# A change to a kernel

A Trainium2 kernel in Tile for eight cores. Each change is traced through the code before it is run; then its result is given, and at the end why.

## The inputs

From the reference program:

~~~python
kernel_name = 'mk_seq_postln_d1_jaxref_r4_942cfd'
~~~

The reference program's inputs, by name, type and shape, before any split over the cores:

~~~text
L0_attn_x: bfloat16 [4, 2048, 256]
L0_attn_sin: bfloat16 [1369, 16]
L0_attn_cos: bfloat16 [1369, 16]
L0_attn_w_qkv: bfloat16 [256, 768]
L0_attn_b_qkv: bfloat16 [768]
L0_attn_w_proj: bfloat16 [256, 256]
L0_attn_b_proj: bfloat16 [256]
L0_ffn_w_gate: bfloat16 [704, 256]
L0_ffn_w_up: bfloat16 [704, 256]
L0_ffn_w_down: bfloat16 [256, 704]
~~~

## The kernel

This version passes the check below.

~~~python
import concourse.bass as bass
import concourse.tile as tile
from concourse import mybir
from concourse.masks import make_identity
F32 = mybir.dt.float32
BF16 = mybir.dt.bfloat16
I32 = mybir.dt.int32
ALU = mybir.AluOpType
ACTF = mybir.ActivationFunctionType
AX = mybir.AxisListType
N_TOK, C, H, DH = 2048, 256, 16, 16
N_ROPE = 1369
PREFIX = N_TOK - N_ROPE
OWN = N_TOK // 2
INTER = 704
GROUP = [list(range(8))]
ALL = ("core_a", "core_b", "hbm")
def input_shard_spec():
    return {
        "L0_attn_x": (("core_a", "core_b"), None, None),
        "L0_ffn_w_gate": (ALL, None),
        "L0_ffn_w_up": (ALL, None),
        "L0_ffn_w_down": (ALL, None),
    }
def kernel(tc, ins, outs):
    nc = tc.nc
    x = ins["L0_attn_x"]
    cos, sin = ins["L0_attn_cos"], ins["L0_attn_sin"]
    w_qkv, b_qkv = ins["L0_attn_w_qkv"], ins["L0_attn_b_qkv"]
    w_proj, b_proj = ins["L0_attn_w_proj"], ins["L0_attn_b_proj"]
    w_gate, w_up, w_down = ins["L0_ffn_w_gate"], ins["L0_ffn_w_up"], ins["L0_ffn_w_down"]
    out = outs[0]
    V, S, G, T, SY = nc.vector, nc.scalar, nc.gpsimd, nc.tensor, nc.sync
    from contextlib import ExitStack
    with ExitStack() as es:
        pool = lambda **k: es.enter_context(tc.tile_pool(**k))
        cst = pool(name="cst", bufs=1)
        dram = pool(name="dram", bufs=1, space=bass.MemoryType.DRAM)
        wk = pool(name="wk", bufs=3)
        pP = pool(name="pP", bufs=15)
        psS = es.enter_context(tc.psum_pool(name="psS", bufs=3))
        psO = es.enter_context(tc.psum_pool(name="psO", bufs=1))
        psM = es.enter_context(tc.psum_pool(name="psM", bufs=1))
        pid = SY.partition_id()
        half = pid % 2
        vpid = V.partition_id()
        vhalf = vpid % 2
        es.enter_context(tc.manual_schedule())
        csn = cst.tile([128, 2, 16, DH], BF16, name="csn")
        p0, j0 = PREFIX // 16, PREFIX % 16
        for i in range(2):
            V.memset(csn[0 : p0 + 1, i], 1.0 - i)
        xn = cst.tile([128, 16, C], BF16, name="xn")
        xv = x[0, :, :].rearrange("(p j) c -> p j c", j=16)
        wqkv = cst.tile([128, 2, 3 * C], BF16, name="wqkv")
        wv_ = w_qkv[:, :].rearrange("(c p) n -> p c n", p=128)
        bqkv = cst.tile([1, 3 * C], BF16, name="bqkv")
        bv_bc = cst.tile([128, C], BF16, name="bv_bc")
        bp_bc = cst.tile([128, C], BF16, name="bp_bc")
        wp = cst.tile([128, 2, C], BF16, name="wp")
        wgu = cst.tile([88, 2, C], BF16, name="wgu")
        wd = cst.tile([32, INTER], BF16, name="wd")
        for i, src in ((0, cos), (1, sin)):
            S.dma_start(
                out=csn[p0 + 1 : 128, i],
                in_=src[16 - j0 : N_ROPE, :].rearrange("(p j) d -> p j d", j=16),
            )
        for i, src in ((0, cos), (1, sin)):
            S.dma_start(out=csn[p0 : p0 + 1, i, j0:16, :], in_=src[0 : 16 - j0, :].unsqueeze(0))
        S.dma_start(out=wqkv[:, :, 0 : 2 * C], in_=wv_[:, :, 0 : 2 * C])
        for q in range(4):
            hf = half if q < 2 else (1 - half)
            SY.dma_start(
                out=xn[:, q * 4 : q * 4 + 4, :],
                in_=xv[:, bass.ds(hf * 8 + (q % 2) * 4, 4), :],
            )
            if q == 0:
                SY.dma_start(out=bqkv[:], in_=b_qkv[:].unsqueeze(0))
        S.dma_start(out=wqkv[:, :, 2 * C : 3 * C], in_=wv_[:, :, 2 * C : 3 * C])
        SY.dma_start(out=bv_bc[:], in_=b_qkv[2 * C : 3 * C].partition_broadcast(128))
        SY.dma_start(out=bp_bc[:], in_=b_proj[:].partition_broadcast(128))
        SY.dma_start(out=wp[:], in_=w_proj[:, :].rearrange("(c p) n -> p c n", p=128))
        SY.dma_start(out=wgu[:, 0, :], in_=w_gate[:, :])
        SY.dma_start(out=wgu[:, 1, :], in_=w_up[:, :])
        SY.dma_start(out=wd[:], in_=w_down[:, :])
        ident = cst.tile([128, 128], BF16, name="ident")
        make_identity(nc, ident[:])
        identf = cst.tile([128, 128], F32, name="identf")
        one1 = cst.tile([1, 1], BF16, name="one1")
        G.memset(one1[:], 1.0)
        warm = cst.tile([1, 1], F32, name="warm")
        S.activation(warm[:], one1[:], ACTF.Exp)
        mhalf = cst.tile([128, 8], F32, name="mhalf")
        xT = [cst.tile([128, 2, 512], BF16, name=f"xT{i}") for i in range(4)]
        Tt = [cst.tile([128, 512], BF16, name=f"Tt{i}") for i in range(4)]
        KT = [[cst.tile([128, 512], BF16, name=f"KT{h}_{i}") for i in range(4)] for h in range(4)]
        QT = [[cst.tile([128, 512], BF16, name=f"QT{h}_{i}") for i in range(2)] for h in range(4)]
        vA = [cst.tile([128, 4, H, 32], BF16, name=f"vA{i}") for i in range(4)]
        tn = [cst.tile([128, 4, 4, 2, DH], BF16, name=f"tn{i}") for i in range(4)]
        bx = cst.tile([128, 8, C], F32, name="bx")
        bias_row = cst.tile([1, 2, H, 32], BF16, name="bias_row")
        wQK = [cst.tile([128, 2, H, 32], BF16, name=f"wqk{i}") for i in range(2)]
        bqk = cst.tile([128, 8], F32, name="bqk")
        def spread(eng, dst, src):
            eng.tensor_copy(dst[..., 0:16], src)
            eng.tensor_scalar(out=dst[..., 16:24], in0=src[..., 8:16], scalar1=-1.0, scalar2=0.0, op0=ALU.mult, op1=ALU.add)
            eng.tensor_copy(dst[..., 24:32], src[..., 0:8])
        for i in range(2):
            b_ = bqkv[:, i * C : (i + 1) * C].rearrange("p (h d) -> p h d", d=DH)
            d_ = bias_row[:, i]
            G.tensor_copy(d_[:, :, 0:16], b_)
            G.tensor_scalar(out=d_[:, :, 16:24], in0=b_[:, :, 8:16], scalar1=-1.0, scalar2=0.0, op0=ALU.mult, op1=ALU.add)
            G.tensor_copy(d_[:, :, 24:32], b_[:, :, 0:8])
        G.tensor_copy(identf[:], ident[:])
        G.memset(mhalf[:], -0.5)
        for k in range(4):
            G.memset(vA[k][:, :, :, 16:32], 0.0)
            G.memset(vA[k][:, :, :, 16:17], 1.0)
        def w_prep(i, hs):
            for c in range(2):
                src = wqkv[:, c, i * C : (i + 1) * C].rearrange("p (h d) -> p h d", d=DH)[:, hs]
                d_ = wQK[i][:, c, hs]
                V.tensor_copy(d_[:, :, 0:16], src)
                V.tensor_scalar(out=d_[:, :, 16:24], in0=src[:, :, 8:16], scalar1=-1.0, scalar2=None, op0=ALU.mult)
                V.tensor_copy(d_[:, :, 24:32], src[:, :, 0:8])
        dup = cst.tile([128, 4, 2, DH], BF16, name="dup")
        idv = ident[:].rearrange("p (g e d) -> p g e d", g=4, e=2)
        for e in range(2):
            V.tensor_tensor(out=dup[:, :, e, :], in0=idv[:, :, 0, :], in1=idv[:, :, 1, :], op=ALU.add)
        def psum(slot, shape, dt, name):
            if slot == "S":
                return psS.tile(shape, dt, name=name, tag="S")
            return psM.tile(shape, dt, name=name, tag="M")
        def tn_build(pc):
            hf = vhalf if pc < 2 else (1 - vhalf)
            for i in range(2):
                V.tensor_copy(
                    tn[pc][:, :, :, i, :],
                    csn[:, i, bass.ds(hf * 8 + (pc % 2) * 4, 4), :].unsqueeze(2).to_broadcast([128, 4, 4, DH]),
                )
        def do_T(pc, eng, slot="S"):
            ps = psum(slot, [128, 4, 128], BF16, "tps")
            for j in range(4):
                T.transpose(ps[:, j, :], tn[pc][:, j].rearrange("p g i d -> p (g i d)"), ident[:])
            f = S.copy if eng == "S" else V.tensor_copy
            f(Tt[pc][:], ps[:].rearrange("p j t -> p (j t)"))
        def do_xT(pc, eng, slot="S"):
            ps = psum(slot, [128, 2, 4, 128], BF16, "xps")
            for j in range(4):
                for c in range(2):
                    T.transpose(ps[:, c, j, :], xn[:, pc * 4 + j, c * 128 : c * 128 + 128], ident[:])
            f = S.copy if eng == "S" else V.tensor_copy
            f(xT[pc][:], ps[:].rearrange("p c j t -> p c (j t)"))
        def qk_mm(i, hg, pc, slot):
            ps = psum(slot, [128, 512], F32, "qkps")
            for c in range(2):
                T.matmul(
                    ps[:], lhsT=wQK[i][:, c, hg * 4 : hg * 4 + 4, :].rearrange("p h e -> p (h e)"),
                    rhs=xT[pc][:, c, :], start=(c == 0), stop=(c == 1),
                )
            return ps
        def do_K(hg, pc, slot="M"):
            k_evac(hg, pc, qk_mm(1, hg, pc, slot))
        def k_evac(hg, pc, ps):
            V.scalar_tensor_tensor(
                out=KT[hg][pc][:], in0=ps[:], scalar=bqk[:, 4 + hg : 5 + hg], in1=Tt[pc][:], op0=ALU.add, op1=ALU.mult
            )
        def gen_Q(hg, pc, slot="M", eng="V"):
            yield ("M", 0)
            ps = qk_mm(0, hg, pc, slot)
            yield ("E", us(512))
            qq = wk.tile([128, 512], BF16, name="qq", tag="qq")
            V.scalar_tensor_tensor(
                out=qq[:], in0=ps[:], scalar=bqk[:, hg : hg + 1], in1=Tt[pc][:], op0=ALU.add, op1=ALU.mult
            )
            yield ("M", 0)
            ps2 = psum(slot, [128, 512], F32, "qdps")
            T.matmul(ps2[:], lhsT=dup[:].rearrange("p g e d -> p (g e d)"), rhs=qq[:], start=True, stop=True)
            yield ("E", us(512))
            (S.copy if eng == "S" else V.tensor_copy)(QT[hg][pc][:], ps2[:])
        def do_TX(pc):
            ps0 = psM.tile([128, 512], BF16, name="tps", tag="M")
            ps1 = psO.tile([128, 1024], BF16, name="xps", tag="O")
            for j in range(4):
                T.transpose(ps0[:, j * 128 : j * 128 + 128], tn[pc][:, j].rearrange("p g i d -> p (g i d)"), ident[:])
            for j in range(4):
                for c in range(2):
                    o = (c * 4 + j) * 128
                    T.transpose(ps1[:, o : o + 128], xn[:, pc * 4 + j, c * 128 : c * 128 + 128], ident[:])
            V.tensor_copy(Tt[pc][:], ps0[:])
            V.tensor_copy(xT[pc][:], ps1[:].rearrange("p (c t) -> p c t", c=2))
        def do_V4(pc):
            ps = psS.tile([128, 4, C], F32, name="vps", tag="S")
            for j in range(4):
                for c in range(2):
                    T.matmul(
                        ps[:, j], lhsT=xT[pc][:, c, j * 128 : j * 128 + 128],
                        rhs=wqkv[:, c, 2 * C : 3 * C], start=(c == 0), stop=(c == 1),
                    )
            V.tensor_tensor(
                out=vA[pc][:, :, :, 0:16], in0=ps[:].rearrange("p j (h d) -> p j h d", d=DH),
                in1=bv_bc[:].rearrange("p (h d) -> p h d", d=DH).unsqueeze(1).to_broadcast([128, 4, H, DH]), op=ALU.add,
            )
        us = lambda n: (70 + n) / 960.0
        def gen_quant(src, dst, P, nb, tg, half_scale=False, over=False):
            n = nb * 16
            yield ("D", us(n) + 0.4)
            am = wk.tile([P, nb], F32, name="am" + tg, tag="am" + tg)
            sc = wk.tile([P, nb], F32, name="sc" + tg, tag="sc" + tg)
            rc = wk.tile([P, nb], F32, name="rc" + tg, tag="rc" + tg)
            v = src if over else wk.tile([P, nb, 16], F32, name="v" + tg, tag="v" + tg)[:]
            m = wk.tile([P, nb, 16], F32, name="m" + tg, tag="m" + tg)
            bc = lambda t: t[:].unsqueeze(2).to_broadcast([P, nb, 16])
            V.tensor_reduce(out=am[:], in_=src, axis=AX.X, op=ALU.max, apply_absolute_value=True)
            V.tensor_scalar(out=sc[:], in0=am[:], scalar1=(1.0 / 6.0) * (1 + 4e-7), scalar2=1e-12, op0=ALU.mult, op1=ALU.max)
            V.reciprocal(rc[:], sc[:])
            yield ("D", us(n))
            V.tensor_tensor(out=v, in0=src, in1=bc(rc), op=ALU.mult)
            yield ("D", us(n / 2))
            V.tensor_scalar(out=m[:].bitcast(I32), in0=v.bitcast(I32), scalar1=0x7F800000, scalar2=None, op0=ALU.bitwise_and)
            yield ("D", us(n / 2))
            V.tensor_scalar(out=m[:], in0=m[:], scalar1=1.0, scalar2=1.5 * 2.0**22, op0=ALU.max, op1=ALU.mult)
            yield ("D", us(n))
            V.tensor_tensor(out=v, in0=v, in1=m[:], op=ALU.add)
            yield ("D", us(n))
            V.tensor_tensor(out=v, in0=v, in1=m[:], op=ALU.subtract)
            yield ("D", us(n))
            V.scalar_tensor_tensor(out=dst, in0=v, scalar=0.5 if half_scale else 1.0, in1=bc(sc), op0=ALU.mult, op1=ALU.mult)
        blk = lambda ap: ap.rearrange("p (b e) -> p b e", e=16)
        mine = cst.tile([128, 544], BF16, name="mine")
        every = cst.tile([128, 8, 544], BF16, name="every")
        DB = [(0, 128), (128, 256), (256, 352), (352, 480), (480, 608), (608, 704)]
        def gen_weights():
            gq = cst.tile([88, 2, C], BF16, name="gq")
            dq = cst.tile([32, INTER], BF16, name="dq")
            for i in range(2):
                yield from gen_quant(blk(wgu[:, i, :]), blk(gq[:, i, :]), 88, 16, "x", half_scale=(i == 1))
            wdf = wk.tile([32, INTER], F32, name="h", tag="h")
            G.tensor_copy(wdf[:], wd[:])
            yield from gen_quant(blk(wdf[:]), blk(dq[:]), 32, 44, "h", over=True)
            yield ("M", 0)
            ps = psM.tile([128, 544], BF16, name="wps", tag="M")
            for i in range(2):
                for c in range(2):
                    T.transpose(ps[:, (i * 2 + c) * 88 : (i * 2 + c + 1) * 88], gq[:, i, c * 128 : c * 128 + 128], ident[0:88, 0:88])
            for c, (a, b) in enumerate(DB):
                T.transpose(ps[0 : b - a, 352 + c * 32 : 384 + c * 32], dq[:, a:b], ident[0:32, 0:32])
            yield ("E", 1.2)
            V.memset(mine[96:128, :], 0.0)
            V.tensor_copy(mine[:, 0:352], ps[:, 0:352])
            for c, (a, b) in enumerate(DB):
                V.tensor_copy(mine[0 : b - a, 352 + c * 32 : 384 + c * 32], ps[0 : b - a, 352 + c * 32 : 384 + c * 32])
            with tc.collective(replica_groups=GROUP, shared_outs=[every[:]], sems=1) as cc:
                (recv,) = cc.sems
                cc.remote_dma_broadcast_einops(every[:], mine[:], remote_sem=recv, repeat="R p f -> S p R f")
                cc.wait_inc(recv, 16, acquire=[every[:]])
        CH = [(0, 256), (256, 256), (512, 128), (640, 128), (768, 128), (896, 128)]
        order = [(0, 0), (1, 0), (0, 1), (0, 2), (0, 3), (1, 1), (1, 2), (1, 3)] + [(ci, hg) for ci in (2, 3, 4, 5) for hg in range(4)]
        steps = []
        for n, (ci, hg) in enumerate(order):
            q0, Q = CH[ci]
            KS = 512 // Q
            for ktg in range(16 // KS):
                for pr in range(2):
                    steps.append((ci, q0, Q, hg, ktg * KS, KS, pr))
        NP = len(steps) // 2
        rsum = cst.tile([128, OWN // 128, H], F32, name="rsum")
        sts, Ps, ops, onat = {}, {}, {}, {}
        def emit_S(i, defer=False):
            if i >= len(steps):
                return
            ci, q0, Q, hg, kt0, KS, pr = steps[i]
            for b in act + list(bg):
                if isinstance(b, Bg) and b.next and b.key in ((hg, "K"), (hg, "Q", q0 // 512)):
                    flush_m()
                    b.run()
            s = sts.get(i)
            if s is None:
                s = sts[i] = psS.tile([128, 2, 512], F32, name="sT", tag="S")
            qc = q0 % 512
            mms = []
            for k in range(KS):
                for gi in range(2):
                    r = 32 * (2 * pr + gi)
                    kt = kt0 + k
                    mms.append(lambda gi=gi, k=k, r=r, kt=kt: T.matmul(
                        s[:, gi, k * Q : (k + 1) * Q],
                        lhsT=KT[hg][kt // 4][r : r + 32, (kt % 4) * 128 : (kt % 4) * 128 + 128],
                        rhs=QT[hg][q0 // 512][r : r + 32, qc : qc + Q], start=True, stop=True,
                    ))
            if defer:
                return mms
            for f in mms:
                f()
        def busy(i, hg):
            if i >= len(steps):
                return
            s = sts[i] = psS.tile([128, 2, 512], F32, name="sT", tag="S")
            for a, n in DUM:
                T.matmul(s[:, a, 0:n], lhsT=KT[hg][0][:, 0:128], rhs=KT[hg][0][:, 0:n], start=True, stop=True)
        def emit_pair(i):
            a = emit_S(i, True) or []
            b = emit_S(i + 1, True) or []
            while a or b:
                for l in (a, b):
                    for f in l[:2]:
                        f()
                    del l[:2]
        def emit_E(i):
            p = pP.tile([128, 2, 512], BF16, name="pT", tag="P")
            S.activation(p[:], sts.pop(i)[:], ACTF.Exp, scale=0.25)
            Ps[i] = p
        def emit_PV(g):
            ci, q0, Q, hg, kt0, KS, _ = steps[2 * g]
            if kt0 == 0:
                if "oT" not in ops:
                    ops["oT"] = psO.tile([128, 2, 256], F32, name="oT", tag="O")
                ops[ci, hg] = ops["oT"][:, order.index((ci, hg)) % 2]
            o = ops[ci, hg]
            for k in range(KS):
                for pr in range(2):
                    p = Ps[2 * g + pr]
                    for gi in range(2):
                        h4 = 2 * pr + gi
                        kt = kt0 + k
                        T.matmul(
                            o[32 * h4 : 32 * h4 + 32, 0:Q], lhsT=vA[kt // 4][:, kt % 4, hg * 4 + h4, :],
                            rhs=p[:, gi, k * Q : (k + 1) * Q], start=(kt == 0), stop=(kt == 15),
                        )
            del Ps[2 * g], Ps[2 * g + 1]
            return kt0 + KS == 16
        def mtile(shape, dt, name):
            if tail_mode:
                return psS.tile(shape, dt, name=name, tag="S")
            return psM.tile(shape, dt, name=name, tag="M")
        def gen_finish_hg(ci, hg):
            q0, Q = CH[ci]
            nt = Q // 128
            o = ops.pop((ci, hg))
            if hg == 0:
                onat[ci] = wk.tile([128, nt, C], BF16, name="onat", tag="onat", bufs=4)
            yield ("D", us(Q))
            osb = wk.tile([128, Q], F32, name="osb", tag="osb")
            V.tensor_copy(osb[:], o[:, 0:Q])
            yield ("M", 0)
            ps = mtile([128, nt, 4, 32], F32, "onps")
            for t in range(nt):
                T.transpose(ps[:, t].rearrange("p g e -> p (g e)"), osb[:, t * 128 : t * 128 + 128], identf[:])
            yield ("E", 0.5)
            rc = rsum[:, q0 // 128 : q0 // 128 + nt, hg * 4 : hg * 4 + 4]
            V.reciprocal(rc, ps[:, :, :, 16])
            V.tensor_tensor(
                out=onat[ci][:, :, hg * 64 : hg * 64 + 64].rearrange("p t (g d) -> p t g d", d=DH),
                in0=ps[:, :, :, 0:16], in1=rc.unsqueeze(3).to_broadcast([128, nt, 4, DH]), op=ALU.mult,
            )
        tail_mode = []
        obs, left = {}, {}
        def gen_ln(src, dst, tg):
            yield ("D", us(256) + 0.3)
            st6 = wk.tile([128, 6], F32, name="st6" + tg, tag="st6" + tg)
            mv = wk.tile([128, 2], F32, name="mv" + tg, tag="mv" + tg)
            rs = wk.tile([128, 1], F32, name="rs" + tg, tag="rs" + tg)
            V.bn_stats(st6[:], src)
            V.bn_aggr(mv[:], st6[:])
            V.tensor_scalar(out=rs[:], in0=mv[:, 1:2], scalar1=1e-5, scalar2=None, op0=ALU.add)
            G.tensor_tensor(out=rs[:], in0=rs[:], in1=mhalf[:, 0:1], op=ALU.pow)
            yield ("L", 0.9)
            yield ("D", us(256))
            V.tensor_scalar(out=dst, in0=src, scalar1=mv[:, 0:1], scalar2=rs[:], op0=ALU.subtract, op1=ALU.mult)
        def send_out(ci):
            q0, Q = CH[ci]
            nt, j = Q // 128, q0 // 128
            every_o = wk.tile([128, 8, nt, C], BF16, name="every_o", tag="every_o", bufs=1)
            with tc.collective(replica_groups=GROUP, shared_outs=[every_o[:]], sems=1) as cc:
                (recv,) = cc.sems
                cc.remote_dma_broadcast_einops(
                    every_o[:].rearrange("p r t c -> p r (t c)"), obs[ci][:].rearrange("p t c -> p (t c)"),
                    remote_sem=recv, repeat="R p f -> S p R f",
                )
                cc.wait_inc(recv, 16, acquire=[every_o[:]])
            dst = out[:, :, :].rearrange("b (p h j) c -> p b h j c", h=2, p=128)
            last = ci == len(CH) - 1
            for r in range(8):
                e = S if last and r % 2 else SY
                e.dma_start(out=dst[:, r // 2, r % 2, j : j + nt, :], in_=every_o[:, r])
        def gen_ffn(ci, t, split=None):
            q0, Q = CH[ci]
            nt, j = Q // 128, q0 // 128 + t
            if t == 0:
                obs[ci] = wk.tile([128, nt, C], BF16, name="ob", tag="ob", bufs=3)
                left[ci] = nt
            yield ("M", 0)
            on = onat[ci]
            ps = mtile([128, 2, 128], BF16, "otps")
            for c in range(2):
                T.transpose(ps[:, c, :], on[:, t, c * 128 : c * 128 + 128], ident[:])
            yield ("E", us(128))
            oTb = wk.tile([128, 2, 128], BF16, name="oTb", tag="oTb")
            V.tensor_copy(oTb[:], ps[:])
            yield ("M", 0)
            yp = mtile([128, C], F32, "yp")
            for c in range(2):
                T.matmul(yp[:], lhsT=oTb[:, c, :], rhs=wp[:, c, :], start=(c == 0), stop=(c == 1))
            yield ("E", us(256))
            y = wk.tile([128, C], F32, name="y", tag="y")
            V.tensor_tensor(out=y[:], in0=yp[:], in1=bx[:, j, :], op=ALU.add)
            x1 = wk.tile([128, C], F32, name="x1", tag="x1")
            yield from gen_ln(y[:], x1[:], "a")
            xq = wk.tile([128, C], BF16, name="xq", tag="xq")
            yield from gen_quant(blk(x1[:]), blk(xq[:]), 128, 16, "x")
            yield ("M", 0)
            ps = mtile([128, 2, 128], BF16, "xqps")
            for c in range(2):
                T.transpose(ps[:, c, :], xq[:, c * 128 : c * 128 + 128], ident[:])
            yield ("E", us(128))
            xqT = wk.tile([128, 2, 128], BF16, name="xqT", tag="xqT")
            V.tensor_copy(xqT[:], ps[:])
            h = wk.tile([128, INTER], F32, name="h", tag="h")
            hq = wk.tile([128, INTER], BF16, name="hq", tag="hq")
            hqT = wk.tile([128, 6, 128], BF16, name="hqT", tag="hqT")
            if split is not None:
                y2 = psM.tile([128, C], F32, name="y2", tag="M")
                for s in range(2):
                    split(gen_half(s, xqT, h, hq, hqT, y2))
            for s in range(4 if split is None else 0):
                yield ("M", 0.6)
                gu = mtile([128, 2, 256], F32, "gu")
                for i in range(2):
                    for c in range(2):
                        o = (i * 2 + c) * 88
                        T.matmul(
                            gu[:, i, 0:176], lhsT=xqT[:, c, :], rhs=every[:, 2 * s : 2 * s + 2, o : o + 88],
                            start=(c == 0), stop=(c == 1),
                        )
                yield ("T", 0.2)
                th = wk.tile([128, 176], F32, name="thq", tag="thq", bufs=2)
                S.activation(th[:], gu[:, 0, 0:176], ACTF.Tanh, scale=0.5)
                yield ("E", 0.65)
                V.scalar_tensor_tensor(out=th[:], in0=th[:], scalar=1.0, in1=gu[:, 0, 0:176], op0=ALU.add, op1=ALU.mult)
                V.tensor_tensor(out=h[:, s * 176 : s * 176 + 176], in0=th[:], in1=gu[:, 1, 0:176], op=ALU.mult)
            yield ("W", 0)
            if split is None:
                yield from gen_down(h, hq, hqT)
                yield ("M", 0)
                y2 = mtile([128, C], F32, "y2")
                for c in range(6):
                    mm_down(y2, hqT, c)
                yield ("E", us(256))
            else:
                yield ("D", us(256))
            z = wk.tile([128, C], F32, name="z", tag="y")
            V.tensor_tensor(out=z[:], in0=y2[:], in1=x1[:], op=ALU.add)
            yield from gen_ln(z[:], obs[ci][:, t], "b")
            left[ci] -= 1
            if left[ci] == 0:
                send_out(ci)
        def mm_down(y2, hqT, c):
            a, b = DB[c]
            T.matmul(
                y2[:].rearrange("p (r n) -> p r n", r=8), lhsT=hqT[0 : b - a, c, :],
                rhs=every[0 : b - a, :, 352 + c * 32 : 384 + c * 32], start=(c == 0), stop=(c == 5),
            )
        def gen_half(s, xqT, h, hq, hqT, y2):
            n = 352
            yield ("G", 0.9)
            gu = psS.tile([128, 2, 512], F32, name="gu", tag="S")
            for i in range(2):
                for c in range(2):
                    o = (i * 2 + c) * 88
                    T.matmul(
                        gu[:, i, 0:n], lhsT=xqT[:, c, :], rhs=every[:, 4 * s : 4 * s + 4, o : o + 88],
                        start=(c == 0), stop=(c == 1),
                    )
            yield ("A", 0.35)
            th = wk.tile([128, n], F32, name="th", tag="th", bufs=2)
            S.activation(th[:], gu[:, 0, 0:n], ACTF.Tanh, scale=0.5)
            yield ("D", us(n))
            V.scalar_tensor_tensor(out=th[:], in0=th[:], scalar=1.0, in1=gu[:, 0, 0:n], op0=ALU.add, op1=ALU.mult)
            yield ("R", us(n))
            hv = h[:, s * n : s * n + n]
            V.tensor_tensor(out=hv, in0=th[:], in1=gu[:, 1, 0:n], op=ALU.mult)
            hb = blk(hv)
            am = wk.tile([128, 22], F32, name="amt", tag="amt", bufs=2)
            rc = wk.tile([128, 22], F32, name="rct", tag="rct", bufs=2)
            m = wk.tile([128, n], F32, name="mt", tag="mt", bufs=2)
            bc = lambda t_: t_[:].unsqueeze(2).to_broadcast([128, 22, 16])
            yield ("D", us(n))
            V.tensor_reduce(out=am[:], in_=hb, axis=AX.X, op=ALU.max, apply_absolute_value=True)
            yield ("D", 0.09)
            V.tensor_scalar(out=am[:], in0=am[:], scalar1=(1.0 / 6.0) * (1 + 4e-7), scalar2=1e-12, op0=ALU.mult, op1=ALU.max)
            yield ("D", 0.2)
            V.reciprocal(rc[:], am[:])
            yield ("D", us(n))
            V.tensor_tensor(out=hb, in0=hb, in1=bc(rc), op=ALU.mult)
            yield ("A", 0.35)
            S.activation(m[:], hv, ACTF.Abs, scale=2.0**22)
            yield ("D", us(n))
            V.scalar_tensor_tensor(out=hv, in0=m[:], scalar=1.5 * 2.0**22, in1=hv, op0=ALU.max, op1=ALU.add)
            yield ("D", us(n))
            V.scalar_tensor_tensor(out=hv, in0=m[:], scalar=1.5 * 2.0**22, in1=hv, op0=ALU.max, op1=ALU.subtract)
            yield ("D", us(n))
            V.scalar_tensor_tensor(
                out=blk(hq[:, s * n : s * n + n]), in0=hb, scalar=-1.0, in1=bc(am), op0=ALU.mult, op1=ALU.mult
            )
            yield ("M", 0.35)
            ps = mtile([128, 3, 128], BF16, "hqps")
            for c in range(3):
                a, b = DB[3 * s + c]
                T.transpose(ps[0 : b - a, c, :], hq[:, a:b], ident[:])
            yield ("E", us(256))
            V.tensor_copy(hqT[:, 3 * s : 3 * s + 2, :], ps[:, 0:2, :])
            S.copy(hqT[0:96, 3 * s + 2, :], ps[0:96, 2, :])
            yield ("P", 0.65)
            for c in range(3):
                mm_down(y2, hqT, 3 * s + c)
        def gen_down(h, hq, hqT):
            yield from gen_quant(blk(h[:]), blk(hq[:]), 128, 44, "h", over=True)
            yield ("M", 0)
            ps = mtile([128, 6, 128], BF16, "hqps")
            for c, (a, b) in enumerate(DB):
                T.transpose(ps[0 : b - a, c, :], hq[:, a:b], ident[:])
            yield ("E", us(384))
            for c in (0, 3):
                V.tensor_copy(hqT[:, c : c + 2, :], ps[:, c : c + 2, :])
                V.tensor_copy(hqT[0:96, c + 2, :], ps[0:96, c + 2, :])
        from collections import deque
        clk = {"act": 0.0, "dve": 0.0, "m": 0.0}
        bg = deque()
        pri, act = [], []
        class Bg:
            def __init__(self, make, key=None):
                self.key = key
                self.wait = 0
                self.ready = 0.0
                self.after = None
                self.gen = make(self)
                self.step()
            def step(self):
                self.next = next(self.gen, None)
            def run(self):
                while self.next:
                    self.step()
        def flush_m(extra=()):
            for b in list(pri) + list(act) + list(extra):
                while b.next and b.next[0] in "TE":
                    b.next = next(b.gen, None)
            clk["m"] = 0.0
        tn_build(0)
        def tx_half(e):
            ps0 = psM.tile([128, 256], BF16, name="tps", tag="M")
            ps = psS.tile([128, 512], BF16, name="xps", tag="S")
            for j in range(2):
                T.transpose(
                    ps0[:, j * 128 : j * 128 + 128], tn[0][:, 2 * e + j].rearrange("p g i d -> p (g i d)"), ident[:]
                )
            for j in range(2):
                for c in range(2):
                    o = (c * 2 + j) * 128
                    T.transpose(ps[:, o : o + 128], xn[:, 2 * e + j, c * 128 : c * 128 + 128], ident[:])
            S.copy(Tt[0][:, e * 256 : e * 256 + 256], ps0[:])
            V.tensor_copy(xT[0][:, :, e * 256 : e * 256 + 256], ps[:].rearrange("p (c t) -> p c t", c=2))
        def qk_half(i, e, ps):
            for c in range(2):
                T.matmul(
                    ps, lhsT=wQK[i][:, c, 0:4, :].rearrange("p h e -> p (h e)"),
                    rhs=xT[0][:, c, e * 256 : e * 256 + 256], start=(c == 0), stop=(c == 1),
                )
        def rope_half(i, e, ps):
            sl = slice(e * 256, e * 256 + 256)
            dst = KT[0][0][:, sl] if i else wk.tile([128, 512], BF16, name="qq", tag="qq")[:, 0:256]
            V.scalar_tensor_tensor(
                out=dst, in0=ps, scalar=bqk[:, 4 * i : 4 * i + 1], in1=Tt[0][:, sl], op0=ALU.add, op1=ALU.mult
            )
            return dst
        def dup_half(e, qq, f):
            ps = psM.tile([128, 256], F32, name="qdps", tag="M")
            T.matmul(ps[:], lhsT=dup[:].rearrange("p g e d -> p (g e d)"), rhs=qq, start=True, stop=True)
            f(QT[0][0][:, e * 256 : e * 256 + 256], ps[:])
        tx_half(0)
        w_prep(0, slice(0, 4))
        w_prep(1, slice(0, 4))
        bps = psO.tile([128, 8], F32, name="bps", tag="O")
        for i in range(2):
            for hg in range(4):
                T.matmul(
                    bps[:, i * 4 + hg : i * 4 + hg + 1],
                    lhsT=bias_row[:, i, hg * 4 : hg * 4 + 4, :].rearrange("p h e -> p (h e)"),
                    rhs=one1[:], start=True, stop=True,
                )
        V.tensor_copy(bqk[:], bps[:])
        ps = psS.tile([128, 2, 512], F32, name="qkh", tag="S")
        qk_half(0, 0, ps[:, 0, 0:256])
        qk_half(1, 0, ps[:, 1, 0:256])
        qq0 = rope_half(0, 0, ps[:, 0, 0:256])
        rope_half(1, 0, ps[:, 1, 0:256])
        tx_half(1)
        dup_half(0, qq0, S.copy)
        tn_build(1)
        emit_S(0)
        ps = psS.tile([128, 2, 512], F32, name="qkh", tag="S")
        qk_half(1, 1, ps[:, 0, 0:256])
        rope_half(1, 1, ps[:, 0, 0:256])
        emit_S(1)
        do_TX(1)
        emit_S(2)
        emit_S(3)
        do_K(0, 1, "M")
        tn_build(2)
        def more_weights():
            w_prep(0, slice(4, 16))
            w_prep(1, slice(4, 16))
        def second_q():
            ps = psM.tile([128, 256], F32, name="qkh2", tag="M")
            qk_half(0, 1, ps[:])
            dup_half(1, rope_half(0, 1, ps[:]), V.tensor_copy)
        early = {
            0: [(1.3, lambda: do_TX(2))],
            1: [(0.75, lambda: do_K(0, 2)), (1.0, lambda: tn_build(3))],
            2: [(1.3, lambda: do_TX(3))],
            3: [(0.75, lambda: do_K(0, 3))],
            5: [(1.2, lambda: do_V4(0))],
            4: [(1.3, lambda: (more_weights(), second_q()))],
            7: [(1.2, lambda: do_V4(1))],
            9: [(1.2, lambda: do_V4(2))],
            11: [(1.2, lambda: do_V4(3))],
        }
        def gen_K(hg):
            for pc in range(4):
                yield ("M", 0)
                ps = qk_mm(1, hg, pc, "M")
                yield ("E", us(512))
                k_evac(hg, pc, ps)
        def gen_misc():
            yield ("D", 0)
            for j in range(8):
                G.tensor_tensor(out=bx[:, j, :], in0=xn[:, j, :], in1=bp_bc[:], op=ALU.add)
        for hg in range(1, 4):
            bg.append(Bg(lambda b, hg=hg: gen_Q(hg, 0), (hg, "Q", 0)))
            bg.append(Bg(lambda b, hg=hg: gen_K(hg), (hg, "K")))
        bg.append(lambda b: gen_misc())
        bg.append(lambda b: gen_weights())
        for hg in range(4):
            bg.append(Bg(lambda b, hg=hg: gen_Q(hg, 1), (hg, "Q", 1)))
        def on_pv(g):
            ci, q0, Q, hg, _, _, _ = steps[2 * g]
            pri.append(Bg(lambda b: gen_finish_hg(ci, hg)))
            if hg == 3:
                for t in range(Q // 128):
                    bg.append((lambda b, t=t: gen_ffn(ci, t), pri[-1]))
        LAG = 6
        DUM = ((0, 512), (1, 128))
        pv_next = 0
        def spend(b, cost, at):
            clk["dve"] = max(clk["dve"], at) + cost
            b.ready = clk["dve"] + 0.13
        def pe_pieces(at, g, kinds, margin):
            g_used = 0
            for b in pri + act:
                while b.next and b.next[0] in kinds and b.ready + margin <= at:
                    if b.next[0] == "M":
                        if clk["m"] > at:
                            break
                        b.ready = at + 0.5
                        clk["m"] = 1e9
                    else:
                        if g_used or g + 2 >= NP:
                            break
                        g_used += 1
                    b.step()
            return g_used
        def background(g, now, end, lim):
            while len(act) < 3 and bg:
                e = bg[0]
                if isinstance(e, tuple):
                    if e[1].next:
                        break
                    e = e[0]
                bg.popleft()
                act.append(e if isinstance(e, Bg) else Bg(e))
            while True:
                at = max(clk["dve"], now)
                best = None
                for b in pri + act:
                    while b.next and (b.next[0] == "L" or b.next[0] == "W" and not b.wait):
                        b.ready += b.next[1]
                        b.step()
                    if b.next and b.next[0] in "DE" and (best is None or max(b.ready, at) < max(best.ready, at)):
                        best = b
                if best is None or at > lim or best.ready > at + 0.8:
                    break
                kind, cost = best.next
                spend(best, cost, max(at, best.ready))
                if kind == "E":
                    clk["m"] = best.ready
                best.step()
            pe_pieces(end, g, "MG", 0.2)
            pri[:] = [b for b in pri if b.next]
            act[:] = [b for b in act if b.next]
        def tanhs(at):
            for b in pri + act:
                if b.next and b.next[0] == "T" and b.ready <= at:
                    b.step()
                    clk["act"] += 0.2
                    b.ready = at + 0.5
        for g in range(NP):
            last = g == NP - 1
            now = clk["act"]
            emit_E(2 * g)
            tanhs(now + 0.9)
            emit_E(2 * g + 1)
            tanhs(now + 1.81)
            end = clk["act"] = clk["act"] + 1.81
            if g < 10:
                if g:
                    emit_S(2 * g + 3)
                if g >= 9:
                    pe_pieces(now + 0.9, g, "M", 0.4)
            else:
                busy(2 * g + 3, 0)
                pe_pieces(now + 1.0, g, "M", 0.2)
            lag = max(1, LAG - max(0, g - 13) // 2)
            if g < 10:
                emit_S(2 * g + 4)
            while pv_next <= g - lag:
                if emit_PV(pv_next):
                    on_pv(pv_next)
                pv_next += 1
            if g >= 10:
                pe_pieces(now + 1.4, g, "M", 0.2)
                emit_pair(2 * g + 3)
            for cost, fn in early.pop(g, []):
                flush_m()
                fn()
                clk["dve"] = max(clk["dve"], end) + cost
            if 9 <= g and not last:
                background(g, now, end, end - 0.2)
        while pv_next < NP:
            if emit_PV(pv_next):
                on_pv(pv_next)
            pv_next += 1
        def drain(pending):
            while any(b.next for b in pending):
                for b in pending:
                    if b.next:
                        if b.next[0] == "M":
                            flush_m(pending)
                        b.step()
        flag = cst.tile([128, 16], F32, name="flag")
        flags = cst.tile([128, 8, 16], F32, name="flags")
        fbit = cst.tile([1, 1], I32, name="fbit")
        ones = cst.tile([128, 128], F32, name="ones")
        def gen_flag():
            ok = wk.tile([128, OWN // 128 * H], F32, name="ok", tag="ok", bufs=1)
            ok2 = wk.tile([128, 1], F32, name="ok2", tag="ok2", bufs=1)
            r_ = rsum[:].rearrange("p t h -> p (t h)")
            yield ("D", 0.5)
            G.memset(ones[:], 1.0)
            V.tensor_scalar(out=ok[:], in0=r_, scalar1=1e-20, scalar2=None, op0=ALU.is_ge)
            V.scalar_tensor_tensor(out=ok[:], in0=r_, scalar=1e20, in1=ok[:], op0=ALU.is_le, op1=ALU.mult)
            V.tensor_reduce(out=ok2[:], in_=ok[:], axis=AX.X, op=ALU.min)
            V.tensor_scalar(out=ok2[:], in0=ok2[:], scalar1=-1.0, scalar2=1.0, op0=ALU.mult, op1=ALU.add)
            yield ("M", 0)
            ps = mtile([128, 1], F32, "fps")
            T.matmul(ps[:], lhsT=ones[:], rhs=ok2[:], start=True, stop=True)
            yield ("E", 0.2)
            V.tensor_copy(flag[:], ps[:].to_broadcast([128, 16]))
            with tc.collective(replica_groups=GROUP, shared_outs=[flags[:]], sems=1) as cc:
                (recv,) = cc.sems
                cc.remote_dma_broadcast_einops(flags[:], flag[:], remote_sem=recv, repeat="R p f -> S p R f")
                cc.wait_inc(recv, 16, acquire=[flags[:]])
            yield ("D", 0.2)
            fm = wk.tile([1, 1], F32, name="fm", tag="fm", bufs=1)
            V.tensor_reduce(out=fm[:], in_=flags[0:1].rearrange("p r f -> p (r f)"), axis=AX.X, op=ALU.max)
            V.tensor_scalar(out=fbit[:], in0=fm[:], scalar1=1.0, scalar2=0.0, op0=ALU.min, op1=ALU.max)
        def last_pieces(gens):
            tail_mode.append(True)
            eng = {"D": 0.0, "P": 0.0, "A": 0.0}
            on = {"D": "D", "E": "D", "R": "D", "M": "P", "G": "P", "P": "P", "A": "A", "T": "A", "W": "D", "L": "D"}
            held = set()
            for b in gens:
                b.ready = 0.0
            while any(b.next for b in gens):
                best = None
                for i, b in enumerate(gens):
                    if not b.next:
                        continue
                    kind, cost = b.next
                    if kind == "L":
                        b.ready += cost
                        b.step()
                        break
                    if kind == "W":
                        if b.wait:
                            continue
                        b.step()
                        break
                    if kind in "MG" and len(held) >= 3:
                        continue
                    if kind == "P" and b.after is not None and b.after.next:
                        continue
                    start = max(b.ready, eng[on[kind]])
                    if best is None or start < best[0] - 1e-9:
                        best = (start, b, kind, cost)
                else:
                    start, b, kind, cost = best
                    if kind in "MG":
                        held.add(b)
                        cost = cost or 0.4
                    elif kind in "ER":
                        held.discard(b)
                    eng[on[kind]] = start + cost
                    b.ready = start + cost + (0.13 if on[kind] == "D" else 0.25)
                    b.step()
            tail_mode.clear()
        tail = []
        def split_for(b):
            def split(g):
                def counted():
                    yield from g
                    b.wait -= 1
                b.wait += 1
                k = Bg(lambda _: counted())
                k.ready = b.ready
                k.after = tail[-1] if b.wait == 2 else None
                tail.append(k)
            return split
        def start(e):
            return Bg(e[0] if isinstance(e, tuple) else e)
        flush_m()
        rest_ = act + [start(e) for e in list(bg)[:-1]]
        for b in pri:
            b.run()
        lt = Bg(lambda b: gen_ffn(len(CH) - 1, 0, split_for(b)))
        tail += [lt] + rest_ + [Bg(lambda b: gen_flag())]
        last_pieces(tail)
        redo = nc.values_load(fbit[0:1, 0:1], min_val=0, max_val=1)
        with tc.If(redo > 0):
            def scores(t, hd):
                hg, r = hd // 4, 32 * (hd % 4)
                halves = []
                for k2 in range(2):
                    s = psS.tile([128, 2, 512], F32, name="sN", tag="S")
                    for k in range(2):
                        T.matmul(
                            s[:, k], lhsT=QT[hg][t // 4][r : r + 32, (t % 4) * 128 : (t % 4) * 128 + 128],
                            rhs=KT[hg][2 * k2 + k][r : r + 32, :], start=True, stop=True,
                        )
                    halves.append(s)
                return halves
            for t in range(OWN // 128):
                for hd in range(H):
                    ss = scores(t, hd)
                    mx = wk.tile([128, 2], F32, name="mx", tag="mxs", bufs=1)
                    nm = wk.tile([128, 1], F32, name="nm", tag="nms", bufs=1)
                    for k2 in range(2):
                        V.tensor_reduce(
                            out=mx[:, k2 : k2 + 1], in_=ss[k2][:].rearrange("p a b -> p (a b)"), axis=AX.X, op=ALU.max
                        )
                    V.tensor_reduce(out=nm[:], in_=mx[:], axis=AX.X, op=ALU.max)
                    V.tensor_scalar(out=nm[:], in0=nm[:], scalar1=-0.25, scalar2=None, op0=ALU.mult)
                    o = ops["oT"][:, 0, 0:32]
                    for k2 in range(2):
                        p = pP.tile([128, 8, 128], BF16, name="pN", tag="P")
                        S.activation(p[:].rearrange("p a b -> p (a b)"), ss[k2][:].rearrange("p a b -> p (a b)"), ACTF.Exp, bias=nm[:], scale=0.25)
                        ps = psM.tile([128, 8, 128], BF16, name="ptps", tag="M")
                        for k in range(8):
                            T.transpose(ps[:, k], p[:, k], ident[:])
                        pt = pP.tile([128, 8, 128], BF16, name="pTs", tag="P")
                        V.tensor_copy(pt[:], ps[:])
                        for k in range(8):
                            kt = 8 * k2 + k
                            T.matmul(
                                o, lhsT=pt[:, k], rhs=vA[kt // 4][:, kt % 4, hd, :], start=(kt == 0), stop=(kt == 15)
                            )
                    V.reciprocal(nm[:], o[:, 16:17])
                    V.tensor_scalar(
                        out=xT[t // 4][:].rearrange("p c f -> p (c f)").rearrange("p (t c) -> p t c", c=C)[:, t % 4, hd * DH : hd * DH + DH],
                        in0=o[:, 0:16], scalar1=nm[:], scalar2=None, op0=ALU.mult,
                    )
            for ci, (q0, Q) in enumerate(CH):
                for t in range(Q // 128):
                    onat[ci] = xT[q0 // 512][:].rearrange("p c f -> p (c f)").rearrange("p (t c) -> p t c", c=C)[:, q0 % 512 // 128 :, :]
                    drain([Bg(lambda b: gen_ffn(ci, t))])
~~~

## The check

Each version is built for the chip and then run in the instruction-level simulator with its race detector on. The run must end, and the outputs must be finite and agree with the reference within bounds. A version can fail by a data race, a semaphore race, a deadlock, NaN or inf, wrong values, a read of memory that it has not written, or a refusal by the build. The simulator fills memory that was never written with NaN and refuses most reads of bytes that still belong to an earlier tile. Tile gives a tile its slot at its first write; tiles of one tag take their slots in the order in which the code first writes them, while other ready work may be reordered; a deadlock over slots is found when the kernel is built.

## Change 1, to the kernel above

~~~diff
--- before.py
+++ after.py
@@ -423,7 +423,7 @@
                 for s in range(2):
                     split(gen_half(s, xqT, h, hq, hqT, y2))
             for s in range(4 if split is None else 0):
-                yield ("M", 0.6)
+                yield ("M", 0.35)
                 gu = mtile([128, 2, 256], F32, "gu")
                 for i in range(2):
                     for c in range(2):
@@ -648,26 +648,18 @@
                 for t in range(Q // 128):
                     bg.append((lambda b, t=t: gen_ffn(ci, t), pri[-1]))
         LAG = 6
+        A_AT, B_AT, C_AT, EPRI = 1.4, 1.75, 0.6, 0.3
         DUM = ((0, 512), (1, 128))
         pv_next = 0
         def spend(b, cost, at):
             clk["dve"] = max(clk["dve"], at) + cost
             b.ready = clk["dve"] + 0.13
-        def pe_pieces(at, g, kinds, margin):
-            g_used = 0
+        def pe_pieces(at):
             for b in pri + act:
-                while b.next and b.next[0] in kinds and b.ready + margin <= at:
-                    if b.next[0] == "M":
-                        if clk["m"] > at:
-                            break
-                        b.ready = at + 0.5
-                        clk["m"] = 1e9
-                    else:
-                        if g_used or g + 2 >= NP:
-                            break
-                        g_used += 1
+                while b.next and b.next[0] == "M" and max(b.ready, clk["m"]) <= at:
+                    b.ready = at + (b.next[1] or 0.15) + 0.25
+                    clk["m"] = 1e9
                     b.step()
-            return g_used
         def background(g, now, end, lim):
             while len(act) < 3 and bg:
                 e = bg[0]
@@ -684,8 +676,10 @@
                     while b.next and (b.next[0] == "L" or b.next[0] == "W" and not b.wait):
                         b.ready += b.next[1]
                         b.step()
-                    if b.next and b.next[0] in "DE" and (best is None or max(b.ready, at) < max(best.ready, at)):
-                        best = b
+                    if b.next and b.next[0] in "DE":
+                        key = max(b.ready, at) - (EPRI if b.next[0] == "E" else 0)
+                        if best is None or key < bkey:
+                            best, bkey = b, key
                 if best is None or at > lim or best.ready > at + 0.8:
                     break
                 kind, cost = best.next
@@ -693,15 +687,15 @@
                 if kind == "E":
                     clk["m"] = best.ready
                 best.step()
-            pe_pieces(end, g, "MG", 0.2)
+            pe_pieces(end + C_AT)
             pri[:] = [b for b in pri if b.next]
             act[:] = [b for b in act if b.next]
         def tanhs(at):
             for b in pri + act:
-                if b.next and b.next[0] == "T" and b.ready <= at:
+                if b.next and b.next[0] == "T" and b.ready <= at + 0.15:
                     b.step()
                     clk["act"] += 0.2
-                    b.ready = at + 0.5
+                    b.ready = max(b.ready, at) + 0.4
         for g in range(NP):
             last = g == NP - 1
             now = clk["act"]
@@ -714,10 +708,10 @@
                 if g:
                     emit_S(2 * g + 3)
                 if g >= 9:
-                    pe_pieces(now + 0.9, g, "M", 0.4)
+                    pe_pieces(now + 0.9)
             else:
                 busy(2 * g + 3, 0)
-                pe_pieces(now + 1.0, g, "M", 0.2)
+                pe_pieces(now + A_AT)
             lag = max(1, LAG - max(0, g - 13) // 2)
             if g < 10:
                 emit_S(2 * g + 4)
@@ -726,7 +720,7 @@
                     on_pv(pv_next)
                 pv_next += 1
             if g >= 10:
-                pe_pieces(now + 1.4, g, "M", 0.2)
+                pe_pieces(now + B_AT)
                 emit_pair(2 * g + 3)
             for cost, fn in early.pop(g, []):
                 flush_m()
~~~

### Trace

1. The diff, hunk by hunk.
 - `gen_ffn`: the cost in the yield before the `gu` tile goes from `("M", 0.6)` to `("M", 0.35)`. Tile, tag, shape and bank are unchanged.
 - New Python constants `A_AT, B_AT, C_AT, EPRI`.
 - `pe_pieces`: parameters `g`, `kinds` and `margin` go, and with them the "G" branch. Only "M" pieces run, and `b.ready` uses the yielded cost. Touches when a psM tile (tag "M", one slot) is first written.
 - `background`: the choice uses `key`, with "E" favoured by 0.3; the closing call is `pe_pieces(end + C_AT)`.
 - `tanhs`: threshold 0.15 later, different `b.ready`.
 - - Main loop: three calls, two of them with new times.
 No semaphore, AP or operand changes; only issue order does.

2. Names and calls. Is any old four-argument call left? The calls were in `background` (one) and in the loop (`now + 0.9`, `now + 1.0`, `now + 1.4`); all four are rewritten. Is `bkey` read before assignment? `if best is None or key < bkey` short-circuits while `best` is None, and `best, bkey = b, key` sets both. `best = None` restarts each pass. The returned `g_used` had no reader. Closed.

3. Removed "G" handling. Can a "G" piece now stall in the main loop? "G" is yielded only in `gen_half`, reached only through `split(...)`. `on_pv` builds `gen_ffn(ci, t)` with `split=None`; the split version is `lt`, made after the loop and run by `last_pieces`, which maps "G" itself. No main-loop generator can yield G, A, R or P.

4. The single "M" slot is the sharpest place. Can two tiles of tag "M" overlap, the second written in program order before the first one's last read? The new loop runs a piece only if `max(b.ready, clk["m"]) <= at`, then sets `clk["m"] = 1e9` before `b.step()`. A second M fails the test for any real `at`, including `end + 0.6`. The lock opens at `clk["m"] = best.ready` after an "E" step in `background`, or in `flush_m`, which advances every "T"/"E" generator in `pri` and `act` first. Under the lock only its holder can be at "E", since every "E" follows an "M" (or M then T). So the E that opens the lock belongs to the tile held.
 By hand at g=10: the M issued at the end of g=9 leaves 1e9, so `now+1.4` and `now+1.75` do nothing; `background` runs the E and sets `clk["m"]` to its ready time; `end+0.6` may issue the next M. At g=11, `early` calls `flush_m()` first, then `do_V4(3)`. At g=127, `background` is skipped, and the `flush_m()` after the loop releases whatever `now+1.4` or `now+1.75` left. Closed for the first, middle and last trips.

5. M–T–E. `tanhs` runs T earlier, with `b.ready <= at + 0.15`. The `gu` matmuls are already in program order when next is "T", so the tanh reads a written tile. `thq` has bufs=2: under the lock only one generator stands between T and E, so one is live. In `last_pieces` `len(held) >= 3` would allow three, so the 0.35 cost matters there. How many unsplit FFNs can be left? Chunk 4's last PV lies about 16 pairs before the end: 16 × 1.81 = 29 µs, against roughly 13 µs of modelled DVE work and nine M pieces for that FFN. Earlier FFNs: four from chunks 0 and 1, two from 2 and 3, over g 40 to 112, about 130 µs for about 80 µs of work plus finishes. So about one is expected in `rest_`, and `lt` uses tag `th`, not `thq`. Three live `thq` tiles are not expected; this is an estimate.

6. Work that must finish early. Can `emit_S` use `KT` or `QT` before it is written? For a matching key in `act + list(bg)` it calls `flush_m()` then `b.run()`, independent of the timing constants. Closed.

7. `every` against `gen_ffn`. No key guards it, so order depends on pace. `gen_weights` sits in `bg` before every FFN. Before it come 3 × (2 + 4) = 18 M pieces and `gen_misc`. From g=9, at one to two M per pair, these are gone by about g 20 to 27. The weights cost about 2.5 + 2.5 + 5.3 + 1.2 µs of DVE, so about seven to ten pairs. The first FFN needs `(0, 3)` finished: pairs 32 to 39 plus lag 1 and `gen_finish_hg`, so past g=40, and then three more M/E rounds, a norm and a quantization before reading `every`. The margin is several pairs, and the looser thresholds move the weights earlier. `bx` is written by `gen_misc`, ahead of weights.

8. `oT` halves. Each group uses `order.index(...) % 2`, so the copy `V.tensor_copy(osb[:], o[:, 0:Q])` must be issued before the second following group starts: four pairs for chunks 2 to 5. Can EPRI starve it? Its `ready` is 0.0, so its key is `at`; `pri` is scanned first and `<` is strict, so only an E ready before `at + 0.3` beats it. At most one E exists at a time, and within one `background` call another M is issued only by `pe_pieces` after the loop. So in each call the copy is at most one E behind; within a pair or two. Could the `best.ready > at + 0.8` break block it? A D with ready 0.0 never loses to an E more than 0.3 away. Closed.

9. Rotating SBUF tags. `wk` gives three slots for `y`, `x1`, `h`, `hq`, `mx`, `vx` and others; `while len(act) < 3` is unchanged, so at most three users. `osb` is used by `pri`, one finish per four or eight pairs, each with M chances every pair. `onat` has four, `ob` three; FFNs are still taken in order from `bg` behind `if e[1].next: break`. Closed.

10. Tail start. `list(bg)[:-1]` drops the last entry, which must be the last chunk's FFN: the final `on_pv` comes after the last `background`, so nothing pops it. `for b in pri: b.run()` uses psM after `flush_m()`, with no open M tile. `y2` in the split then takes the M slot while `mtile` uses psS in tail mode. The psS count is limited by `held`, as the code prints.

11. Weighing. No data path changes; all hazards are of program order. The riskiest access is the extra M write at `end + C_AT`, closed by `clk["m"] = 1e9` with its reset only on E or `flush_m`. What remains is pace: `every` before weights, and `thq` in the tail; both have estimated margins. The forecast is that the version passes.

Verdict before the run: it passes the check (chance of passing: 88 in 100).

### Result

The version deadlocked.

~~~text
concourse.bass_interp.DeadlockException: Deadlock detected!
Tile x1_5367 (needed by I-5454, InstTensorScalarPtr from kernel.py::369) is waiting for a slot of tag 'x1' (without tag= or offset=, a tile's tag is its name) of pool 'wk' (bufs=3); all of that tag's slots are held by x1_4685, x1_4955, x1_5332.
Tile gu_5485 (needed by I-5486, InstMatmult from kernel.py::470) is waiting for a slot of tag 'S' of pool 'psS' (bufs=3); all of that tag's slots are held by fps_5361, gu_5447, otps_5333.
If the tiles on a line above must be live at the same time, raise bufs= for their tag or give some of them another tag.
Core 0, ins I-5460, InstTensorReduce from kernel.py::214 deadlocked waiting for instruction I-5454, InstTensorScalarPtr from kernel.py::369 to start in instruction I-5460
Core 0, ins I-5461, InstTensorScalarPtr from kernel.py::215 deadlocked waiting for instruction I-5460, InstTensorReduce from kernel.py::214 to complete in instruction I-5461
Core 0, ins I-5462, InstReciprocal from kernel.py::216 deadlocked waiting for instruction I-5461, InstTensorScalarPtr from kernel.py::215 to complete in instruction I-5462
Core 0, ins I-5468, InstTensorReduce from kernel.py::214 deadlocked waiting for instruction I-5454, InstTensorScalarPtr from kernel.py::369 to complete in instruction I-5468
Core 0, ins I-5468, InstTensorReduce from kernel.py::214 deadlocked waiting for instruction I-5462, InstReciprocal from kernel.py::216 to start in instruction I-5468
Core 0, ins I-5469, InstTensorScalarPtr from kernel.py::215 deadlocked waiting for instruction I-5468, InstTensorReduce from kernel.py::214 to complete in instruction I-5469
Core 0, ins I-5470, InstReciprocal from kernel.py::216 deadlocked waiting for instruction I-5469, InstTensorScalarPtr from kernel.py::215 to complete in instruction I-5470
Core 0, ins I-5471, InstTensorTensor from kernel.py::218 deadlocked waiting for instruction I-5460, InstTensorReduce from kernel.py::214 to complete in instruction I-5471
[cut]
~~~

## Trying a fix

The message says that `x1_5367`, first written by I-5454, needs a slot of tag 'x1' while `x1_4685`, `x1_4955` and `x1_5332` hold all three. The reduces I-5460 and I-5468 wait behind it; the `gu_5485` line is likely a consequence. Each `gen_ffn` holds its `x1` from the first norm until `z`, so at least four FFNs are open. `len(act) < 3` admits three, but the tail adds `lt` and everything in `list(bg)[:-1]`; step 9 counted only `act`. The retimed `pe_pieces` calls and choice of pieces leave more FFNs unfinished at the tail; no single constant can be named. The repair tried here bounds FFNs entering `last_pieces` to three including `lt`. More `x1` slots would leave `y`, `h`, `hq`, `xqT` and two-slot `thq` exposed, so the oldest are finished first.

~~~diff
--- before.py
+++ after.py
@@ -825,4 +825,6 @@
         for b in pri:
             b.run()
+        while sum(bool(b.next) for b in rest_) > 2:
+            rest_.pop(0).run()
         lt = Bg(lambda b: gen_ffn(len(CH) - 1, 0, split_for(b)))
         tail += [lt] + rest_ + [Bg(lambda b: gen_flag())]
~~~

At most two unfinished FFNs join `lt`, so three tiles suffice for `x1`, `y`, `h`, `hq`, `xqT` and `hqT`, and two for `thq`. Before that, `flush_m` has closed every M tile and `pri` has run, so `run()` finishes each old FFN through the one psM slot, and at most the three in `act` hold tiles. The new risk is a different order of sends and of tail pieces, or another ordering fault that the deadlock hid; both look small. Chance of passing: 82 in 100.

The patched version passed the check.

The run confirms that running the oldest entries of `rest_` until at most two are unfinished, before `lt` is made, removes the deadlock; the patched version was not run on a chip. The patch cures the fault and keeps every line of change 1. It gives up the interleaving of those FFNs with the tail. Which retimed line left them open, and whether more `x1` slots would have failed, no run tested.

## Why change 1 failed

The rule that decides the case comes from the message and the stated check: a tile waits at its first write for a slot of its tag. `last_pieces(tail)` interleaves every generator in its list, and its `held` set limits only the "M" and "G" pieces, not the SBUF tiles that a generator keeps between pieces. The last reader of an `x1` is the `z` add of its own FFN, and for the three holders that add stands behind I-5454 in the order of the Vector engine, so no slot comes free. Before the change nothing printed bounded the tail either; the old pace protected it, since that version passes the check.

The changed times and the E preference alter how far the FFNs get before the tail, and the 0.35 also alters the order in `last_pieces`; the share of each was not measured.

On a chip. The build stops while the instructions are being ordered, so no program exists and nothing reaches a chip.

The trace in hindsight. Step 5 went wrong: "So about one is expected in `rest_`". It compared modelled DVE work with elapsed time and never stepped the scheduler, where one lock serialises the M pieces. The waiting `gu_5485` is written at line 470, in `gen_half`, which only `lt` reaches, so `lt` already has one of the four `x1` tiles and at least three unfinished FFNs stood in `rest_`. Step 5 then counted only `thq`, although `x1`, the `y`-tagged `y` and `z`, `h` and others rotate in three slots.

Step 9 wrote "at most three users" from `while len(act) < 3`, which holds in the main loop only. The tail's list shows no cap, so three FFNs in `act` plus `lt` already exceed three slots. Whether four were left needed the clock model stepped by hand.

Step 10 relied on `held` for psS but did not set it against the SBUF tags. Step 3 is right for the main loop. Step 8's "within a pair or two" is an estimate. Step 7 concerns nothing that the message reports. Step 11 was wrong to name only `every` and `thq` as what remained: the SBUF tags of step 9 were not closed in the tail.

To carry over. When a change alters only pacing constants of a hand-written scheduler, count the generators left for the final interleaver and compare them with the slots of every tag each one holds across its pieces; a cap in the main loop does not bound the tail.
